# A change to a kernel

A Trainium2 kernel in raw Bass. Each change is traced through the code before it is run; then its result is given, and at the end why.

## The kernel

This version passes the check below. Parts that the changes do not touch are left out, as marked.

~~~python
from contextlib import ExitStack
import concourse.bass as bass
from concourse import mybir
F32 = mybir.dt.float32
F32R = mybir.dt.float32r
BF16 = mybir.dt.bfloat16
I32 = mybir.dt.int32
U32 = mybir.dt.uint32
ALU = mybir.AluOpType
ACT = mybir.ActivationFunctionType
AX_X = mybir.AxisListType.X
P = 128
# ... lines 13 to 20 left out
def program(nc, x, W, gate_w, wg, wu, wd, W_qkv, W_out, b_out, ln_g, ln_b, out):
    z = Names()
    z.B, z.L, z.D = x.shape
    z.E, _, z.DE = wg.shape
    z.KD = z.D // P
# ... lines 26 to 28 left out
    z.REGION = z.B * z.L + P
    z.SLOTS = z.TILES + z.E
# ... lines 31 to 33 left out
    z.sorted_dram = nc.dram_tensor("sorted_rows", (z.E * z.REGION, z.D), F32)
    z.expert_dram = nc.dram_tensor("expert_rows", (z.SLOTS * P, z.D), F32)
    with ExitStack() as whole:
        def sb(name, shape, dt=F32):
            return whole.enter_context(nc.sbuf_tensor(name, shape, dt))
# ... lines 39 to 43 left out
        z.ident = sb("ident", [P, P])
# ... lines 45 to 47 left out
        z.before = sb("before", [P, P], BF16)
# ... lines 49 to 66 left out
def scope(nc, ctx):
    def sb(name, shape, dt=F32):
        return ctx.enter_context(nc.sbuf_tensor(name, shape, dt))
    def ps(name, shape):
        return ctx.enter_context(nc.psum_tensor(name, shape, F32))
    def sems(names):
        return {n: ctx.enter_context(nc.semaphore(n)) for n in names.split()}
    return sb, ps, sems
def prologue(nc, z, W, gate_w, W_qkv, W_out, b_out, ln_g, ln_b):
    KD, D, E, DE, NK, NV = z.KD, z.D, z.E, z.DE, z.NK, z.NV
    with ExitStack() as ctx:
        sb, ps, sems = scope(nc, ctx)
# ... lines 79 to 97 left out
        block = ctx.enter_context(nc.Block())
        @block.sync
        def _(sp):
            sp.dma_start(w_s[:], W.rearrange("(k p) n -> p k n", p=P)).then_inc(g["w_loaded"], 16)
            sp.dma_start(gate_s[:], gate_w).then_inc(g["gate_loaded"], 16)
            sp.dma_start(w2_s[:], W_qkv.rearrange("(k p) n -> p k n", p=P)).then_inc(g["w2_loaded"], 16)
            sp.dma_start(wo_s[:], W_out.rearrange("(k p) n -> p k n", p=P)).then_inc(g["wo_loaded"], 16)
            for dst, src in ((z.bout, b_out), (lng_s, ln_g), (lnb_s, ln_b)):
                sp.dma_start(dst[:], src.partition_broadcast(P)).then_inc(g["rows_loaded"], 16)
            sp.wait_ge(g["rows_loaded"], 48)
        @block.gpsimd
        def _(pool):
            nc.gpsimd.memset(z.ident[:], 0.0).then_inc(g["blank"], 1)
            nc.gpsimd.memset(tri_s[:], 1.0).then_inc(g["blank"], 1)
            nc.gpsimd.memset(z.causal[:], 0.0).then_inc(g["blank"], 1)
            nc.gpsimd.memset(col_s[:], 0.0).then_inc(g["blank"], 1)
            pool.wait_ge(g["blank"], 4)
            nc.gpsimd.affine_select(out=z.ident[:], in_=z.ident[:], compare_op=ALU.not_equal, fill=1.0, base=0,
                                    pattern=[[-1, P]], channel_multiplier=1).then_inc(g["consts"], 1)
            nc.gpsimd.affine_select(out=tri_s[:], in_=tri_s[:], compare_op=ALU.is_gt, fill=0.0, base=0,
                                    pattern=[[1, P]], channel_multiplier=-1).then_inc(g["consts"], 1)
            nc.gpsimd.affine_select(out=z.causal[:], in_=z.causal[:], compare_op=ALU.is_ge, fill=MASKED, base=0,
                                    pattern=[[-1, P]], channel_multiplier=1).then_inc(g["consts"], 1)
            nc.gpsimd.memset(col_s[0:1, D:D + 1], 1.0).then_inc(g["consts"], 1)
            nc.gpsimd.memset(ones_s[:], 1.0).then_inc(g["consts"], 1)
            nc.gpsimd.iota(ids[:], pattern=[[1, z.SLOTS]], base=0, channel_multiplier=0).then_inc(g["consts"], 1)
            nc.gpsimd.iota(pid[:], pattern=[[0, 1]], base=0, channel_multiplier=1).then_inc(g["consts"], 1)
            nc.gpsimd.memset(z.neg_half[:], -0.5).then_inc(g["placed"], 1)
            nc.gpsimd.memset(z.eps[:], LN_EPS).then_inc(g["placed"], 1)
            for e in range(E):
                nc.gpsimd.memset(z.first_rank[:, :, e:e + 1], float(E - e)).then_inc(g["placed"], 1)
                nc.gpsimd.memset(z.region0[:, e:e + 1], float(e * z.REGION)).then_inc(g["placed"], 1)
                nc.gpsimd.memset(z.next_row[:, e:e + 1], float(e * z.REGION)).then_inc(g["placed"], 1)
            nc.gpsimd.memset(z.place[:, z.TILES:], 0.0).then_inc(g["placed"], 1)
            pool.wait_ge(g["placed"], 3 + 3 * E)
        @block.tensor
        def _(pe):
            pe.wait_ge(g["consts"], 7)
            pe.wait_ge(g["gate_loaded"], 16)
            for k in range(KD):
                t = nc.tensor.transpose(gate_ps[:, k, 0:E], gate_s[:, k * P:(k + 1) * P], z.ident[0:E, 0:E])
            t.then_inc(g["gate_turned"], 1)
            pe.wait_ge(g["w2_loaded"], 16)
            pe.wait_ge(g["wo_loaded"], 16)
            for m, src in enumerate((w2_s[:, :, 0:D], w2_s[:, :, D:2 * D], w2_s[:, :, 2 * D:3 * D], wo_s[:, :, :])):
                for k in range(KD):
                    for j in range(KD):
                        t = nc.tensor.transpose(turn_ps[:, m, k, j * P:(j + 1) * P], src[:, j, k * P:(k + 1) * P], z.ident[:])
                t.then_inc(g["turned_ready"], 1)
            pe.wait_ge(g["turned_copied"], 4)
            for m, (a, b) in enumerate(((0, 1), (2, 3))):
                for j in range(KD):
                    for k in range(KD):
                        t = nc.tensor.matmul(fold_ps[:, m, j, :], turned[:, a, k, j * P:(j + 1) * P], turned[:, b, k, :],
                                             start=(k == 0), stop=(k == KD - 1))
                t.then_inc(g["folded_ready"], 1)
        @block.scalar
        def _(act):
            for m in range(4):
                act.wait_ge(g["turned_ready"], m + 1)
                nc.scalar.activation(turned[:, m], turn_ps[:, m], ACT.Copy).then_inc(g["turned_copied"], 1)
            for m, dst in enumerate((z.wqk, z.wvo)):
                act.wait_ge(g["folded_ready"], m + 1)
                nc.scalar.activation(dst[:], fold_ps[:, m], ACT.Copy).then_inc(g["folded_copied"], 1)
            act.wait_ge(g["folded_copied"], 2)
        @block.vector
        def _(dve):
            dve.wait_ge(g["w_loaded"], 16)
            nc.vector.tensor_copy(kg_s[:, :, 0:D], w_s[:, :, D:2 * D]).then_inc(g["staged"], 1)
            nc.vector.tensor_copy(v_s[:, :, 0:D], w_s[:, :, 2 * D:3 * D]).then_inc(g["staged"], 1)
            nc.vector.memset(v_s[:, :, D:NV], 0.0).then_inc(g["staged"], 1)
            dve.wait_ge(g["gate_turned"], 1)
            nc.vector.tensor_copy(kg_s[:, :, D:NK], gate_ps[:, :, 0:E]).then_inc(g["staged"], 1)
            dve.wait_ge(g["staged"], 4)
            pairs = ((z.wq, w_s[:, :, 0:D]), (z.wkg, kg_s[:]), (z.wv, v_s[:]))
            for dst, src in pairs:
                nc.vector.tensor_copy(dst[:, 0], src).then_inc(g["rounded"], 1)
            for i, (dst, src) in enumerate(pairs):
                dve.wait_ge(g["rounded"], i + 1)
                nc.vector.tensor_tensor(dst[:, 1], src, dst[:, 0].bitcast(F32), ALU.subtract).then_inc(g["split"], 1)
            dve.wait_ge(g["consts"], 7)
            for dst, src in ((z.ones_r, ones_s), (z.ones_b, ones_s), (z.sum_col, col_s), (z.before, tri_s),
                             (z.slot_id, ids), (z.row_id, pid)):
                nc.vector.tensor_copy(dst[:], src[:]).then_inc(g["split"], 1)
            dve.wait_ge(g["rows_loaded"], 48)
            nc.vector.tensor_scalar(z.lng_half[:], lng_s[:], 0.5, None, ALU.mult).then_inc(g["split"], 1)
            nc.vector.tensor_scalar(z.lnb_half[:], lnb_s[:], 0.5, None, ALU.mult).then_inc(g["split"], 1)
            dve.wait_ge(g["split"], 11)
def spread(nc, dve, g, buf, b, rows, D):
    dve.wait_ge(g["stats_done"], rows * b + rows)
    st = buf.stats
    nc.vector.tensor_tensor(buf.pair[:], st[:, :, 1:3], st[:, :, 4:6], ALU.add).then_inc(g["halves_met"], 1)
    nc.vector.tensor_tensor(buf.diff[:], st[:, :, 1], st[:, :, 4], ALU.subtract).then_inc(g["halves_met"], 1)
    dve.wait_ge(g["halves_met"], 2 * b + 2)
    nc.vector.tensor_scalar(buf.mean[:], buf.pair[:, :, 0], 0.5, None, ALU.mult).then_inc(g["mean_ready"], 1)
    nc.vector.scalar_tensor_tensor(buf.diff2[:], buf.diff[:], 0.25, buf.diff[:], ALU.mult, ALU.mult).then_inc(g["diff_squared"], 1)
    dve.wait_ge(g["diff_squared"], b + 1)
    nc.vector.scalar_tensor_tensor(buf.var[:], buf.pair[:, :, 1], 1.0 / D, buf.diff2[:], ALU.mult, ALU.add).then_inc(g["var_ready"], 1)
# ... lines 196 to 199 left out
def first_layer(nc, z):
    B, KD, D, E, NK, NV = z.B, z.KD, z.D, z.E, z.NK, z.NV
    with ExitStack() as ctx:
        sb, ps, sems = scope(nc, ctx)
# ... lines 204 to 213 left out
        norm.pair = sb("pair", [P, CPB * CT, 2])
# ... lines 215 to 240 left out
        g = sems("stats_done halves_met mean_ready diff_squared var_ready eps_added rstd_ready xn_ready xn_rounded xn_split t_ready t_rounded t_split "
# ... lines 242 to 245 left out
        xa_loaded = [ctx.enter_context(nc.semaphore(f"xa_loaded{h}")) for h in range(CPB)]
        scattered = [ctx.enter_context(nc.semaphore(f"scattered{h}")) for h in range(CPB)]
        block = ctx.enter_context(nc.Block())
# ... lines 249 to 256 left out
        def _(sp):
            for h in range(CPB):
                sp.dma_start(xa[:, h], z.x_rows[h]).then_inc(xa_loaded[h], 16)
            with sp.Fori(1, B) as b:
                for h in range(CPB):
                    sp.wait_ge(g["xn_ready"], CPB * b - CPB + h + 1)
                    sp.dma_start(xa[:, h], z.x_rows[CPB * b + h]).then_inc(xa_loaded[h], 16)
            sp.wait_ge(xa_loaded[CPB - 1], 16 * B)
        @block.tensor
        def _(pe):
            def turn(b, h, reused):
                pe.wait_ge(g["xn_ready"], CPB * b + h + 1)
                if reused:
                    pe.wait_ge(g["q_full"], KD * (CPB * b - CPB + h + 1))
                for k in range(KD):
                    for t in range(CT):
                        i = nc.tensor.transpose(wide[:, h, k, t * P:(t + 1) * P], xn[:, h, t, k * P:(k + 1) * P], z.ident[:])
                i.then_inc(g["t_ready"], 1)
# ... lines 275 to 288 left out
            def keys(b, h, before):
                pe.wait_ge(g["t_split"], CPB * b + h + 1)
                for t in range(CT):
                    if before[t] is not None:
# ... lines 293 to 339 left out
            turn(0, 0, False)
            turn(0, 1, False)
# ... lines 342 to 348 left out
            with pe.Fori(1, B) as b:
                turn(b, 0, True)
                sums(b - 1, 1)
                turn(b, 1, True)
# ... lines 353 to 367 left out
        @block.scalar
        def _(act):
            def round_turned(b, h):
                act.wait_ge(g["t_ready"], CPB * b + h + 1)
                nc.scalar.activation(xt2[:, h, 0], wide[:, h], ACT.Copy).then_inc(g["t_rounded"], 1)
            def round_sums(b):
                act.wait_ge(g["m_done"], CPB * b + CPB)
                nc.scalar.activation(m2[:, 0], m_ps[:], ACT.Copy).then_inc(g["m_rounded"], 1)
                nc.scalar.activation(ks2[:, 0], ks_ps[:, 0:D], ACT.Copy).then_inc(g["m_rounded"], 1)
# ... lines 377 to 384 left out
            def round_kv(b):
                for j in range(KD):
                    act.wait_ge(g["kv_ready"], KD * b + j + 1)
                    nc.scalar.activation(kv2[:, 0, j, :], kv_slot(j)[:, 0:NV], ACT.Copy).then_inc(g["kv_rounded"], 1)
            def round_xn(b, h):
                act.wait_ge(g["xn_ready"], CPB * b + h + 1)
                act.wait_ge(g["m_done"], CPB * b)
                nc.scalar.activation(xn2[:, h, 0], xn[:, h], ACT.Copy).then_inc(g["xn_rounded"], 1)
            def round_keys(b, h):
                act.wait_ge(g["k_full"], CT * (CPB * b + h + 1))
                nc.scalar.activation(k2[:, h, 0], kf[:, h], ACT.Copy).then_inc(g["k_rounded"], 1)
            def round_q(b, h):
                act.wait_ge(g["q_full"], KD * (CPB * b + h + 1))
                nc.scalar.activation(qt2[:, h, 0], qf[:, h], ACT.Copy).then_inc(g["q_rounded"], 1)
            def scale_rows(b, h):
                for t in range(CT):
                    act.wait_ge(g["zinv_ready"], CT * (CPB * b + h) + t + 1)
                    nc.scalar.activation(z.res[:, bass.ds(CT * CPB * b + CT * h + t, 1), :], v_slot(h, t)[:, 0:D].unsqueeze(1),
                                         ACT.Copy, scale=zinv[:, h, t:t + 1]).then_inc(g["rows_ready"], 1)
# ... lines 404 to 415 left out
            with act.Fori(1, B) as b:
# ... lines 417 to 436 left out
        @block.vector
        def _(dve):
# ... lines 439 to 444 left out
            def norm_apply(b, h, reused):
                dve.wait_ge(g["rstd_ready"], b + 1)
                if reused:
                    dve.wait_ge(scattered[h], 16 * CT * b)
                    dve.wait_ge(g["xn_split"], CPB * b - CPB + h + 1)
                for t in range(CT):
                    n = h * CT + t
                    i = nc.vector.tensor_scalar(xn[:, h, t, :], xa[:, h, t, :], norm.mean[:, n:n + 1], rstd[:, n:n + 1],
                                                ALU.subtract, ALU.mult)
# ... lines 454 to 461 left out
            def keys(b, h):
                for t in range(CT):
# ... lines 464 to 467 left out
                    nc.vector.scalar_tensor_tensor(kf[:, h, t, :], k_slot(h, t)[:, 0:D], 0.0, kf[:, h, t, :], ALU.max, ALU.add).then_inc(g["k_full"], 1)
                    nc.vector.tensor_copy(logit[:, h, t, :], k_slot(h, t)[:, D:NK]).then_inc(g["k_read"], 1)
            def q(b, h):
                for j in range(KD):
# ... lines 472 to 475 left out
                    nc.vector.scalar_tensor_tensor(qf[:, h, j, :], wide[:, h, j, :], 0.0, qf[:, h, j, :], ALU.max, ALU.add).then_inc(g["q_full"], 1)
# ... lines 477 to 480 left out
            def route(b, h):
# ... lines 482 to 487 left out
                nc.vector.tensor_tensor(tied[:, h], tied[:, h], z.first_rank[:], ALU.mult).then_inc(g["ties_ranked"], 1)
# ... lines 489 to 493 left out
                nc.vector.tensor_copy(z.chosen[:, bass.ds(CT * CPB * b + CT * h, CT), :], pick[:, h]).then_inc(g["pick_kept"], 1)
            def place(b, h):
# ... lines 496 to 498 left out
                if not (isinstance(b, int) and b == 0 and h == 0):
                    dve.wait_ge(g["base_moved"], c - 1)
                nc.vector.tensor_tensor(row[:, h], o[:, 0:CT * E].rearrange("p (t e) -> p t e", e=E),
                                        z.next_row[:].unsqueeze(1).to_broadcast([P, CT, E]), ALU.add).then_inc(g["row_based"], 1)
                dve.wait_ge(g["row_based"], c)
                nc.vector.tensor_tensor(z.next_row[:], o[:, CT * E:CT * E + E], z.next_row[:], ALU.add).then_inc(g["base_moved"], 1)
                nc.vector.tensor_tensor(row[:, h], row[:, h], pick[:, h], ALU.mult).then_inc(g["row_masked"], 1)
                dve.wait_ge(g["row_masked"], c)
                nc.vector.tensor_reduce(row_f[:, h], row[:, h], AX_X, ALU.add).then_inc(g["row_found"], 1)
                dve.wait_ge(g["row_found"], c)
                nc.vector.tensor_copy(row_u[:, h], row_f[:, h]).then_inc(g["row_ready"], 1)
                nc.vector.tensor_copy(z.place[:, bass.ds(CT * CPB * b + CT * h, CT)], row_f[:, h]).then_inc(g["row_kept"], 1)
            def divisors(b, h):
                for t in range(CT):
                    n = CT * (CPB * b + h) + t + 1
                    dve.wait_ge(g["v_ready"], n)
                    nc.vector.tensor_scalar(zsum[:, h, t:t + 1], v_slot(h, t)[:, D:D + 1], Z_EPS, 2.0, ALU.add, ALU.mult).then_inc(g["zsum_ready"], 1)
# ... lines 516 to 553 left out
            with dve.Fori(1, LAST) as b:
# ... lines 555 to 561 left out
            nc.vector.tensor_scalar(pad_f[:], z.next_row[:], z.row_id[:, 0:1], None, ALU.add).then_inc(g["pads_based"], 1)
# ... lines 563 to 565 left out
        @block.gpsimd
        def _(pool):
            def norm_scale(b):
                pool.wait_ge(g["var_ready"], b + 1)
                nc.gpsimd.tensor_tensor(var_eps[:], norm.var[:], z.eps[:], ALU.add).then_inc(g["eps_added"], 1)
# ... lines 571 to 583 left out
            def scatter(b, h):
                for t in range(CT):
                    nc.gpsimd.indirect_dma_start(
                        out=z.sorted_dram.ap(), out_offset=bass.IndirectOffsetOnAxis(ap=row_u[:, h, t:t + 1], axis=0),
# ... lines 588 to 599 left out
                scatter(b, 1)
                split_q(b, 1)
            norm_scale(0)
            with pool.Fori(0, LAST) as b:
                body(b, True)
            nc.gpsimd.memset(zeros[:], 0.0).then_inc(g["zeroed"], 1)
            body(LAST, False)
            pool.wait_ge(g["pads_ready"], 1)
            pool.wait_ge(g["zeroed"], 1)
            for e in range(E):
                nc.gpsimd.indirect_dma_start(
                    out=z.sorted_dram.ap(), out_offset=bass.IndirectOffsetOnAxis(ap=pad_u[:, e:e + 1], axis=0),
                    in_=zeros[:], in_offset=None).then_inc(g["pads_stored"], 16)
            for h in range(CPB):
                pool.wait_ge(scattered[h], 16 * CT * B)
# ... lines 615 to 620 stand in the diff
        wdn = sb("wdn", [DE, E, D])
        held = sb("held", [P, E])
        held_i = sb("held_i", [P, E], I32)
        tiles_i = sb("tiles_i", [P, E], I32)
        tiles = sb("tiles", [P, E])
        ends = sb("ends", [P, E])
        starts = sb("starts", [P, E])
        moved = sb("moved", [P, E])
        one_col = sb("one_col", [P, E])
        past = sb("past", [P, SLOTS, E])
        past_end = sb("past_end", [P, SLOTS, E])
        owner = sb("owner", [P, SLOTS])
        start = sb("start", [P, SLOTS])
        within = sb("within", [P, SLOTS])
        real = sb("real", [P, SLOTS])
        row_a = sb("row_a", [P, SLOTS])
        row_b = sb("row_b", [P, SLOTS])
        owner_c = sb("owner_c", [P, SLOTS])
        row_i = sb("row_i", [P, SLOTS], I32)
# ... lines 640 to 664 stand in the diff
                for half, src in ((0, wg), (1, wu)):
                    sp.dma_start(wgu[:, k, :, half * DE:(half + 1) * DE],
# ... lines 667 to 705 stand in the diff
                if reused:
# ... lines 707 to 714 stand in the diff
                pe.wait_ge(g["hid_ready"], n + 1)
                if reused:
# ... lines 717 to 781 stand in the diff
            def link(ins):
                nonlocal count
                count += 1
                ins.then_inc(g["step"], 1)
                dve.wait_ge(g["step"], count)
            link(nc.vector.tensor_tensor(held[:], z.next_row[:], z.region0[:], ALU.subtract))
            link(nc.vector.tensor_scalar(held[:], held[:], float(P - 1), None, ALU.add))
            link(nc.vector.tensor_copy(held_i[:], held[:]))
            link(nc.vector.tensor_scalar(tiles_i[:], held_i[:], P.bit_length() - 1, None, ALU.arith_shift_right))
            link(nc.vector.tensor_copy(tiles[:], tiles_i[:]))
            link(nc.vector.memset(one_col[:], 1.0))
            link(nc.vector.tensor_tensor_scan(ends[:], one_col[:], tiles[:], 0.0, ALU.mult, ALU.add))
            link(nc.vector.tensor_tensor(starts[:], ends[:], tiles[:], ALU.subtract))
            shape = [P, SLOTS, E]
            link(nc.vector.tensor_tensor(past[:], ends[:].unsqueeze(1).to_broadcast(shape), z.slot_id[:].unsqueeze(2).to_broadcast(shape), ALU.is_le))
            link(nc.vector.tensor_reduce(owner[:], past[:], AX_X, ALU.add))
            link(nc.vector.tensor_tensor(past_end[:], past[:], ends[:].unsqueeze(1).to_broadcast(shape), ALU.mult))
            link(nc.vector.tensor_reduce(start[:], past_end[:], AX_X, ALU.max))
            link(nc.vector.tensor_tensor(within[:], z.slot_id[:], start[:], ALU.subtract))
            link(nc.vector.tensor_scalar(real[:], owner[:], float(E), None, ALU.is_lt))
            link(nc.vector.tensor_scalar(row_a[:], owner[:], float(z.REGION), float(-(E - 1) * z.REGION), ALU.mult, ALU.add))
            link(nc.vector.scalar_tensor_tensor(row_b[:], within[:], float(P), row_a[:], ALU.mult, ALU.add))
            link(nc.vector.tensor_tensor(row_b[:], row_b[:], real[:], ALU.mult))
            link(nc.vector.tensor_scalar(row_b[:], row_b[:], float((E - 1) * z.REGION), None, ALU.add))
            link(nc.vector.tensor_scalar(owner_c[:], owner[:], float(E - 1), None, ALU.min))
            link(nc.vector.tensor_copy(row_i[:], row_b[:]))
            nc.vector.tensor_copy(owner_i[:], owner_c[:]).then_inc(g["tables_ready"], 1)
            link(nc.vector.scalar_tensor_tensor(moved[:], starts[:], float(P), z.region0[:], ALU.mult, ALU.subtract))
            link(nc.vector.tensor_tensor(shift_all[:], z.chosen[:], moved[:].unsqueeze(1).to_broadcast([P, z.TILES, E]), ALU.mult))
            link(nc.vector.tensor_reduce(shift[:], shift_all[:], AX_X, ALU.add))
# ... lines 812 to 833 stand in the diff
    with ExitStack() as ctx:
        sb, ps, sems = scope(nc, ctx)
        xin = sb("xin", [P, CPB, CT, D])
        moe = sb("moe", [P, CPB, CT, D])
        gather_u = sb("gather_u", [P, CPB, CT], U32)
        norm = Names()
        norm.stats = sb("stats2", [P, CPB * CT, 6])
        norm.pair = sb("pair2", [P, CPB * CT, 2])
        norm.diff = sb("diff2", [P, CPB * CT])
        norm.diff2 = sb("diff_sq2", [P, CPB * CT])
        norm.mean = sb("mean2", [P, CPB * CT])
        norm.var = sb("var2", [P, CPB * CT])
        var_eps = sb("var_eps2", [P, CPB * CT])
        rstd = sb("rstd2", [P, CPB * CT])
# ... lines 848 to 864 left out
        th = sb("th2", [P, CPB, CT, D])
# ... lines 866 to 869 left out
        g = sems("index_ready moe_scaled x1_ready stats_done halves_met mean_ready diff_squared var_ready eps_added rstd_ready var_scaled var_scaled2 neps_added "
                 "nrstd_ready xn_ready t_ready t_copied q_ready q_copied v_ready v_copied s_ready s_masked top_found "
                 "top_ready p_ready pt_ready pt_copied att_ready z_scaled z_ready z_tanh gate_ready total_based inv_ready "
                 "att_scaled gated out_ready")
        per_half = lambda name: [ctx.enter_context(nc.semaphore(f"{name}{h}")) for h in range(CPB)]
        x_loaded, moe_loaded, out_stored = per_half("x_loaded"), per_half("moe_loaded"), per_half("out_stored")
        block = ctx.enter_context(nc.Block())
        LAST = B - 1
        tiles = lambda b, h, t=0, n=CT: z.res[:, bass.ds(CT * CPB * b + CT * h + t, n), :]
        @block.sync
        def _(sp):
            def load(b, h):
                sp.dma_start(xin[:, h], z.x_rows[CPB * b + h]).then_inc(x_loaded[h], 16)
            def store(b, h):
                sp.wait_ge(g["out_ready"], CPB * b + h + 1)
                sp.dma_start(z.out_rows[CPB * b + h], att[:, h]).then_inc(out_stored[h], 16)
            load(0, 0)
            load(0, 1)
            with sp.Fori(0, LAST) as b:
                for h in range(CPB):
                    sp.wait_ge(g["x1_ready"], CPB * b + h + 1)
                    load(b + 1, h)
                store(b, 0)
                store(b, 1)
            store(LAST, 0)
            store(LAST, 1)
            for h in range(CPB):
                sp.wait_ge(out_stored[h], 16 * B)
        @block.tensor
        def _(pe):
            W0, W1 = 0, 1
            def turn(b, h, before):
                pe.wait_ge(g["xn_ready"], CPB * b + h + 1)
                if before is not None:
                    pe.wait_ge(*before)
                for k in range(KD):
                    for t in range(CT):
                        i = nc.tensor.transpose(wide[:, W0, k, t * P:(t + 1) * P], xn[:, h, t, k * P:(k + 1) * P], z.ident[:])
                i.then_inc(g["t_ready"], 1)
            def q(b, h, slot, before):
                pe.wait_ge(g["t_copied"], CPB * b + h + 1)
# ... lines 911 to 924 left out
            def scores(b, h):
                pe.wait_ge(g["q_copied"], CPB * b + h + 1)
                pe.wait_ge(g["s_masked"], CPB * b - CPB + h + 1 if not isinstance(b, int) else max(CPB * b - CPB + h + 1, 0))
# ... lines 928 to 932 left out
            def turn_probs(b, h):
                pe.wait_ge(g["p_ready"], CT * (CPB * b + h + 1))
                for t in range(CT):
                    i = nc.tensor.transpose(pt_ps[:, h, t, :], pr[:, h, t, :], z.ident[:])
# ... lines 937 to 945 left out
            turned = lambda b, h: (g["t_copied"], CPB * b + h + 1)
# ... lines 947 to 958 left out
            turn(0, 0, None)
            turn(0, 1, turned(0, 0))
            rest(0)
            with pe.Fori(1, B) as b:
                turn(b, 0, v_read(b - 1, 1))
                turn_probs(b - 1, 1)
                attend(b - 1, 1, W1, att_read(b - 1, 0))
                turn(b, 1, turned(b, 0))
# ... lines 967 to 969 left out
        @block.scalar
        def _(act):
            def copy_turned(b, h):
                act.wait_ge(g["t_ready"], CPB * b + h + 1)
                nc.scalar.activation(xt[:, h], wide[:, 0], ACT.Copy).then_inc(g["t_copied"], 1)
            def copy_q(b, h):
                act.wait_ge(g["q_ready"], CPB * b + h + 1)
                nc.scalar.activation(qt[:, h], wide[:, 1 - h], ACT.Copy).then_inc(g["q_copied"], 1)
            def exp(b, h):
                act.wait_ge(g["top_ready"], CPB * b + h + 1)
                for t in range(CT):
                    nc.scalar.activation(pr[:, h, t, :], sm[:, h, t, :], ACT.Exp, bias=ntop[:, h, t:t + 1], scale=SCALE,
                                         accum_out=total[:, h, t:t + 1]).then_inc(g["p_ready"], 1)
            def copy_probs(b, h):
                act.wait_ge(g["pt_ready"], CPB * b + h + 1)
                nc.scalar.activation(prt[:, h], pt_ps[:, h], ACT.Copy).then_inc(g["pt_copied"], 1)
            def tanh(b, h):
                act.wait_ge(g["z_ready"], CPB * b + h + 1)
                nc.scalar.activation(th[:, h], zg[:, h], ACT.Tanh).then_inc(g["z_tanh"], 1)
            def body(b, first):
                copy_turned(b, 0)
                if not first:
                    copy_probs(b - 1, 1)
                copy_turned(b, 1)
                copy_q(b, 0)
                copy_q(b, 1)
                tanh(b, 0)
                exp(b, 0)
                exp(b, 1)
                copy_probs(b, 0)
                tanh(b, 1)
            body(0, True)
            with act.Fori(1, B) as b:
                body(b, False)
            copy_probs(LAST, 1)
        @block.vector
        def _(dve):
            def index(b, h):
                nc.vector.tensor_copy(gather_u[:, h], z.place[:, bass.ds(CT * CPB * b + CT * h, CT)]).then_inc(g["index_ready"], 1)
            def first_result(b, h):
# ... lines 1010 to 1012 left out
                nc.vector.tensor_tensor(moe[:, h], moe[:, h], tiles(b, h), ALU.mult).then_inc(g["moe_scaled"], 1)
                dve.wait_ge(g["moe_scaled"], c)
                nc.vector.tensor_tensor(tiles(b, h), moe[:, h], xin[:, h], ALU.add).then_inc(g["x1_ready"], 1)
# ... lines 1016 to 1021 left out
            def norm_apply(b, h):
                dve.wait_ge(g["rstd_ready"], b + 1)
                for t in range(CT):
                    n = h * CT + t
                    i = nc.vector.tensor_scalar(xn[:, h, t, :].unsqueeze(1), tiles(b, h, t, 1), norm.mean[:, n:n + 1], rstd[:, n:n + 1],
                                                ALU.subtract, ALU.mult)
                i.then_inc(g["xn_ready"], 1)
            def scale_gate(b, h, reused):
                if reused:
# ... lines 1031 to 1033 left out
                for t in range(CT):
                    n = h * CT + t
                    i = nc.vector.scalar_tensor_tensor(zg[:, h, t, :], xn[:, h, t, :], rstd_n[:, n:n + 1], z.lng_half[:], ALU.mult, ALU.mult)
                i.then_inc(g["z_scaled"], 1)
            def mask(b, h):
                c = CPB * b + h + 1
                dve.wait_ge(g["s_ready"], c)
                nc.vector.tensor_tensor(sm[:, h], s_ps[:, h], z.causal[:].unsqueeze(1).to_broadcast([P, CT, P]), ALU.add).then_inc(g["s_masked"], 1)
# ... lines 1042 to 1044 left out
                nc.vector.tensor_scalar(ntop[:, h], top[:, h], -SCALE, None, ALU.mult).then_inc(g["top_ready"], 1)
# ... lines 1046 to 1048 left out
            def gate(b, h):
                dve.wait_ge(g["z_tanh"], CPB * b + h + 1)
                nc.vector.scalar_tensor_tensor(zg[:, h], th[:, h], 1.0, zg[:, h], ALU.add, ALU.mult).then_inc(g["gate_ready"], 1)
            def attend(b, h):
                c = CPB * b + h + 1
                dve.wait_ge(g["p_ready"], CT * c)
                nc.vector.tensor_scalar(total_eps[:, h], total[:, h], Z_EPS, None, ALU.add).then_inc(g["total_based"], 1)
# ... lines 1056 to 1060 left out
                for t in range(CT):
                    o = wide[:, 1, t // 2, (t % 2) * D:(t % 2 + 1) * D]
                    nc.vector.scalar_tensor_tensor(att[:, h, t, :], o, inv[:, h, t:t + 1], z.bout[:], ALU.mult, ALU.add).then_inc(g["att_scaled"], 1)
                dve.wait_ge(g["att_scaled"], CT * c)
                dve.wait_ge(g["gate_ready"], c)
                nc.vector.tensor_tensor(att[:, h], att[:, h], zg[:, h], ALU.mult).then_inc(g["gated"], 1)
            def body(b, first, more):
                if not first:
                    attend(b - 1, 1)
                scale_gate(b, 0, not first)
                scale_gate(b, 1, not first)
# ... lines 1072 to 1078 left out
                gate(b, 0)
# ... lines 1080 to 1083 left out
                gate(b, 1)
# ... lines 1085 to 1092 left out
            with dve.Fori(2, LAST) as b:
# ... lines 1094 to 1096 left out
        @block.gpsimd
        def _(pool):
            def indexed(b, h):
                pool.wait_ge(g["index_ready"], CPB * b + h + 1)
            def gather(b, h):
                for t in range(CT):
                    nc.gpsimd.indirect_dma_start(
                        out=moe[:, h, t, :], out_offset=None, in_=z.expert_dram.ap(),
                        in_offset=bass.IndirectOffsetOnAxis(ap=gather_u[:, h, t:t + 1], axis=0)).then_inc(moe_loaded[h], 16)
            def norm_scale(b):
                pool.wait_ge(g["var_ready"], b + 1)
                var = norm.var[:]
                nc.gpsimd.tensor_tensor(var_eps[:], var, z.eps[:], ALU.add).then_inc(g["eps_added"], 1)
# ... lines 1110 to 1112 left out
                nc.gpsimd.tensor_tensor(var_n[:], var, rstd[:], ALU.mult).then_inc(g["var_scaled"], 1)
                pool.wait_ge(g["var_scaled"], b + 1)
                nc.gpsimd.tensor_tensor(var_n2[:], var_n[:], rstd[:], ALU.mult).then_inc(g["var_scaled2"], 1)
                pool.wait_ge(g["var_scaled2"], b + 1)
                nc.gpsimd.tensor_tensor(var_n_eps[:], var_n2[:], z.eps[:], ALU.add).then_inc(g["neps_added"], 1)
                pool.wait_ge(g["neps_added"], b + 1)
                nc.gpsimd.tensor_tensor(rstd_n[:], var_n_eps[:], z.neg_half[:], ALU.pow).then_inc(g["nrstd_ready"], 1)
            def shift_gate(b, h):
                pool.wait_ge(g["z_scaled"], CPB * b + h + 1)
                nc.gpsimd.tensor_tensor(zg[:, h], zg[:, h], z.lnb_half[:].unsqueeze(1).to_broadcast([P, CT, D]), ALU.add).then_inc(g["z_ready"], 1)
            def result(b, h):
                pool.wait_ge(g["gated"], CPB * b + h + 1)
                nc.gpsimd.tensor_tensor(att[:, h], att[:, h], tiles(b, h), ALU.add).then_inc(g["out_ready"], 1)
            def body(b, first, more):
                if not first:
# ... lines 1128 to 1145 left out
            with pool.Fori(1, LAST) as b:
# ... lines 1147 to 1166 left out
~~~

## The check

Each version is built for the chip and then run in the instruction-level simulator with its race detector on. The run must end, and the outputs must be finite and agree with the reference within bounds. A version can fail by a data race, a semaphore race, a deadlock, NaN or inf, wrong values, a read of memory that it has not written, or a refusal by the build. The simulator fills memory that was never written with NaN and refuses most reads of bytes that still belong to an earlier tile.

## Change 1, to the kernel above

~~~diff
--- before.py
+++ after.py
@@ -615,6 +615,10 @@
             pool.wait_ge(g["pads_stored"], 16 * E)
 def experts(nc, z, wg, wu, wd):
     KD, D, E, DE, SLOTS = z.KD, z.D, z.E, z.DE, z.SLOTS
+    QUAD = 4
+    PAIRS = SLOTS // 2
+    ROUNDS = PAIRS // QUAD
+    assert PAIRS == ROUNDS * QUAD
     with ExitStack() as ctx:
         sb, ps, sems = scope(nc, ctx)
         wgu = sb("wgu", [P, KD, E, 2 * DE])
@@ -640,25 +644,34 @@
         owner_i = sb("owner_i", [P, SLOTS], I32)
         shift_all = sb("shift_all", [P, z.TILES, E])
         shift = sb("shift", [P, z.TILES])
-        xg = sb("xg", [P, 2, 2, D])
-        xgt = sb("xgt", [P, 2, KD, 2, P])
+        xg = sb("xg", [P, QUAD, 2, D])
+        xgt = sb("xgt", [P, QUAD, KD, 2, P])
         gate = sb("gate", [P, 2, 2, DE])
         hid = sb("hid", [P, 2, 2, DE])
         hidt = sb("hidt", [DE, 2, 2, P])
         th = sb("th", [P, 2, 2, D])
-        y = sb("y", [P, 2, 2, D])
+        y = sb("y", [P, QUAD, 2, D])
         t_ps = ps("t_ps", [P, 2, KD, 2, P])
         gu_ps = ps("gu_ps", [P, 2, 512])
         ht_ps = ps("ht_ps", [P, 2, 512])
         y_ps = ps("y_ps", [P, 2, 2, D])
         g = sems("weights_loaded step tables_ready t_ready t_copied gu_ready gate_relu squared hid_ready ht_ready ht_copied y_ready y_tanh "
                  "silu_ready")
-        loaded = [ctx.enter_context(nc.semaphore(f"loaded{i}")) for i in range(2)]
-        stored = [ctx.enter_context(nc.semaphore(f"stored{i}")) for i in range(2)]
+        loaded = [[ctx.enter_context(nc.semaphore(f"loaded{u}_{i}")) for i in range(QUAD)] for u in range(2)]
+        stored = [ctx.enter_context(nc.semaphore(f"stored{i}")) for i in range(QUAD)]
         block = ctx.enter_context(nc.Block())
-        PAIRS = SLOTS // 2
-        assert PAIRS % 2 == 0
         y_rows = z.expert_dram.ap().rearrange("(n u p) d -> n p u d", u=2, p=P)
+        def load(eng, n, i, u):
+            first = eng.value_load(row_i[0:1, bass.ds(n * 2 + u, 1)], min_val=0, max_val=E * z.REGION - P)
+            eng.dma_start(xg[:, i, u, :], z.sorted_dram.ap()[bass.ds(first, P), :]).then_inc(loaded[u][i], 16)
+        def load_again(eng, n, i, u):
+            eng.wait_ge(g["t_ready"], n + i - QUAD + 1)
+            load(eng, n + i, i, u)
+        def load_first(eng, u):
+            for i in range(QUAD):
+                load(eng, i, i, u)
+            for i in range(QUAD):
+                load_again(eng, QUAD, i, u)
         @block.sync
         def _(sp):
             for k in range(KD):
@@ -667,39 +680,43 @@
                                  src[:, k * P:(k + 1) * P, :].rearrange("e p d -> p e d")).then_inc(g["weights_loaded"], 16)
             sp.dma_start(wdn[:], wd.rearrange("e d h -> d e h")).then_inc(g["weights_loaded"], 16)
             sp.wait_ge(g["tables_ready"], 1)
-            def load(n, i):
-                for u in range(2):
-                    first = sp.value_load(row_i[0:1, bass.ds(n * 2 + u, 1)], min_val=0, max_val=E * z.REGION - P)
-                    if u == 0:
-                        sp.wait_ge(g["t_ready"], n - 1)
-                    sp.dma_start(xg[:, i, u, :], z.sorted_dram.ap()[bass.ds(first, P), :]).then_inc(loaded[i], 16)
-            for i in range(2):
-                for u in range(2):
-                    first = sp.value_load(row_i[0:1, 2 * i + u:2 * i + u + 1], min_val=0, max_val=E * z.REGION - P)
-                    sp.dma_start(xg[:, i, u, :], z.sorted_dram.ap()[bass.ds(first, P), :]).then_inc(loaded[i], 16)
-            with sp.Fori(1, PAIRS // 2) as two:
-                n = two * 2
-                for i in range(2):
-                    load(n + i, i)
-                for i in range(2):
-                    sp.wait_ge(g["silu_ready"], n - 2 + i + 1)
-                    sp.dma_start(y_rows[n - 2 + i], y[:, i]).then_inc(stored[i], 16)
-            for i in range(2):
-                sp.wait_ge(g["silu_ready"], PAIRS - 2 + i + 1)
-                sp.dma_start(y_rows[PAIRS - 2 + i], y[:, i]).then_inc(stored[i], 16)
-            for i in range(2):
-                sp.wait_ge(stored[i], 16 * (PAIRS // 2))
+            def store(n, i):
+                sp.wait_ge(g["silu_ready"], n + i + 1)
+                sp.dma_start(y_rows[n + i], y[:, i]).then_inc(stored[i], 16)
+            load_first(sp, 0)
+            with sp.Fori(0, ROUNDS - 2) as r:
+                for i in range(QUAD + 1):
+                    if i < QUAD:
+                        load_again(sp, r * QUAD + 2 * QUAD, i, 0)
+                    if i == QUAD:
+                        store(r * QUAD, i - 2)
+                        store(r * QUAD, i - 1)
+                    elif i >= 2:
+                        store(r * QUAD, i - 2)
+            for n in range(PAIRS - 2 * QUAD, PAIRS, QUAD):
+                for i in range(QUAD):
+                    store(n, i)
+            for i in range(QUAD):
+                sp.wait_ge(stored[i], 16 * ROUNDS)
+        @block.gpsimd
+        def _(pool):
+            pool.wait_ge(g["tables_ready"], 1)
+            load_first(pool, 1)
+            with pool.Fori(0, ROUNDS - 2) as r:
+                for i in range(QUAD):
+                    load_again(pool, r * QUAD + 2 * QUAD, i, 1)
         @block.tensor
         def _(pe):
             pe.wait_ge(g["tables_ready"], 1)
             pe.wait_ge(g["weights_loaded"], 16 * (2 * KD + 1))
             def turn(n, i, reused):
-                pe.wait_ge(loaded[i], (n - i) * 16 + 32)
+                for u in range(2):
+                    pe.wait_ge(loaded[u][i], (n - i) * (16 // QUAD) + 16)
                 if reused:
                     pe.wait_ge(g["t_copied"], n - 1)
                 for k in range(KD):
                     for u in range(2):
-                        t = nc.tensor.transpose(t_ps[:, i, k, u, :], xg[:, i, u, k * P:(k + 1) * P], z.ident[:])
+                        t = nc.tensor.transpose(t_ps[:, i % 2, k, u, :], xg[:, i, u, k * P:(k + 1) * P], z.ident[:])
                 t.then_inc(g["t_ready"], 1)
             def gate_up(n, i, e, reused):
                 pe.wait_ge(g["t_copied"], n + 1)
@@ -707,8 +724,8 @@
                     pe.wait_ge(g["hid_ready"], n - 1)
                 for u in range(2):
                     for k in range(KD):
-                        m = nc.tensor.matmul(gu_ps[:, i, u * 2 * DE:(u + 1) * 2 * DE], xgt[:, i, k, u, :],
-                                             wgu[:, k, bass.ds(e[u], 1), :].rearrange("p a f -> p (a f)"),
+                        m = nc.tensor.matmul(gu_ps[:, i % 2, u * 2 * DE:(u + 1) * 2 * DE], xgt[:, i, k, u, :],
+                                             wgu[:, k, bass.ds(e[i][u], 1), :].rearrange("p a f -> p (a f)"),
                                              start=(u == 0 and k == 0), stop=(k == KD - 1), skip_group_check=True)
                 m.then_inc(g["gu_ready"], 1)
             def hidden_ready(n, reused):
@@ -717,65 +734,84 @@
                     pe.wait_ge(g["ht_copied"], n - 1)
             def turn_hidden(n, i):
                 for u in range(2):
-                    t = nc.tensor.transpose(ht_ps[0:DE, i, u * P:(u + 1) * P], hid[:, i, u, :], z.ident[:])
+                    t = nc.tensor.transpose(ht_ps[0:DE, i % 2, u * P:(u + 1) * P], hid[:, i % 2, u, :], z.ident[:])
                 t.then_inc(g["ht_ready"], 1)
             def down(n, i, e, reused):
                 pe.wait_ge(g["ht_copied"], n + 1)
                 if reused:
                     pe.wait_ge(g["silu_ready"], n - 1)
                 for u in range(2):
-                    m = nc.tensor.matmul(y_ps[:, i, u, :], hidt[:, i, u, :],
-                                         wdn[:, bass.ds(e[u], 1), :].rearrange("p a h -> p (a h)"),
+                    m = nc.tensor.matmul(y_ps[:, i % 2, u, :], hidt[:, i % 2, u, :],
+                                         wdn[:, bass.ds(e[i][u], 1), :].rearrange("p a h -> p (a h)"),
                                          start=(u == 0), stop=True, skip_group_check=True)
                 m.then_inc(g["y_ready"], 1)
-            def owners(n):
-                return [pe.value_load(owner_i[0:1, bass.ds(n * 2 + u, 1)], min_val=0, max_val=E - 1) for u in range(2)]
-            def two_pairs(n, first, last):
-                e = [owners(n + i) for i in range(2)]
-                for i in range(2):
-                    gate_up(n + i, i, e[i], not first)
-                for i in range(2):
-                    hidden_ready(n + i, not first)
+            def four_pairs(n, first, last):
+                e = [[pe.value_load(owner_i[0:1, bass.ds((n + i) * 2 + u, 1)], min_val=0, max_val=E - 1) for u in range(2)]
+                     for i in range(QUAD)]
+                up = lambda i: gate_up(n + i, i, e, not first or i >= 2)
+                dn = lambda i: down(n + i, i, e, not first or i >= 2)
+                def turns(i):
+                    hidden_ready(n + i, not first or i >= 2)
                     if not last:
-                        turn(n + 2 + i, i, True)
+                        turn(n + QUAD + i, i, True)
                     turn_hidden(n + i, i)
-                for i in range(2):
-                    down(n + i, i, e[i], not first)
-            turn(0, 0, False)
-            turn(1, 1, False)
-            two_pairs(0, True, False)
-            with pe.Fori(1, PAIRS // 2 - 1) as two:
-                two_pairs(two * 2, False, False)
-            two_pairs(PAIRS - 2, False, True)
+                up(0)
+                up(1)
+                turns(0)
+                up(2)
+                turns(1)
+                dn(0)
+                up(3)
+                turns(2)
+                dn(1)
+                turns(3)
+                dn(2)
+                dn(3)
+            for i in range(QUAD):
+                turn(i, i, i >= 2)
+            four_pairs(0, True, False)
+            with pe.Fori(1, ROUNDS - 1) as r:
+                four_pairs(r * QUAD, False, False)
+            four_pairs(PAIRS - QUAD, False, True)
         @block.scalar
         def _(act):
-            def copy_turned(n, i):
+            def copy_turned(n, i, reused):
                 act.wait_ge(g["t_ready"], n + 1)
-                if not isinstance(n, int):
-                    act.wait_ge(g["gu_ready"], n - 1)
-                nc.scalar.activation(xgt[:, i], t_ps[:, i], ACT.Copy).then_inc(g["t_copied"], 1)
+                if reused:
+                    act.wait_ge(g["gu_ready"], n - QUAD + 1)
+                nc.scalar.activation(xgt[:, i], t_ps[:, i % 2], ACT.Copy).then_inc(g["t_copied"], 1)
             def relu(n, i):
                 act.wait_ge(g["gu_ready"], n + 1)
-                o = gu_ps[:, i, 0:4 * DE].rearrange("p (u f) -> p u f", u=2)
-                nc.scalar.activation(gate[:, i], o[:, :, 0:DE], ACT.Relu).then_inc(g["gate_relu"], 1)
+                o = gu_ps[:, i % 2, 0:4 * DE].rearrange("p (u f) -> p u f", u=2)
+                nc.scalar.activation(gate[:, i % 2], o[:, :, 0:DE], ACT.Relu).then_inc(g["gate_relu"], 1)
             def copy_hidden(n, i):
                 act.wait_ge(g["ht_ready"], n + 1)
-                nc.scalar.activation(hidt[:, i], ht_ps[0:DE, i, 0:2 * P].rearrange("p (u t) -> p u t", u=2), ACT.Copy).then_inc(g["ht_copied"], 1)
+                nc.scalar.activation(hidt[:, i % 2], ht_ps[0:DE, i % 2, 0:2 * P].rearrange("p (u t) -> p u t", u=2), ACT.Copy).then_inc(g["ht_copied"], 1)
             def tanh(n, i):
                 act.wait_ge(g["y_ready"], n + 1)
-                nc.scalar.activation(th[:, i], y_ps[:, i], ACT.Tanh, scale=0.5).then_inc(g["y_tanh"], 1)
-            def two_pairs(n, last):
-                for f in (relu, copy_turned, copy_hidden, tanh):
-                    for i in range(2):
-                        if f is not copy_turned:
-                            f(n + i, i)
-                        elif not last:
-                            f(n + 2 + i, i)
-            copy_turned(0, 0)
-            copy_turned(1, 1)
-            with act.Fori(0, PAIRS // 2 - 1) as two:
-                two_pairs(two * 2, False)
-            two_pairs(PAIRS - 2, True)
+                nc.scalar.activation(th[:, i % 2], y_ps[:, i % 2], ACT.Tanh, scale=0.5).then_inc(g["y_tanh"], 1)
+            def four_pairs(n, last):
+                def turns(i):
+                    if not last:
+                        copy_turned(n + QUAD + i, i, True)
+                    copy_hidden(n + i, i)
+                relu(n, 0)
+                relu(n + 1, 1)
+                turns(0)
+                relu(n + 2, 2)
+                turns(1)
+                tanh(n, 0)
+                relu(n + 3, 3)
+                turns(2)
+                tanh(n + 1, 1)
+                turns(3)
+                tanh(n + 2, 2)
+                tanh(n + 3, 3)
+            for i in range(QUAD):
+                copy_turned(i, i, False)
+            with act.Fori(0, ROUNDS - 1) as r:
+                four_pairs(r * QUAD, False)
+            four_pairs(PAIRS - QUAD, True)
         @block.vector
         def _(dve):
             count = 0
@@ -812,22 +848,26 @@
             link(nc.vector.tensor_tensor(z.place[:, 0:z.TILES], z.place[:, 0:z.TILES], shift[:], ALU.add))
             def hidden(n, i):
                 dve.wait_ge(g["gate_relu"], n + 1)
-                o = gu_ps[:, i, 0:4 * DE].rearrange("p (u f) -> p u f", u=2)
-                nc.vector.scalar_tensor_tensor(hid[:, i], o[:, :, 0:DE], 0.0, gate[:, i], ALU.max, ALU.mult).then_inc(g["squared"], 1)
+                o = gu_ps[:, i % 2, 0:4 * DE].rearrange("p (u f) -> p u f", u=2)
+                nc.vector.scalar_tensor_tensor(hid[:, i % 2], o[:, :, 0:DE], 0.0, gate[:, i % 2], ALU.max, ALU.mult).then_inc(g["squared"], 1)
                 dve.wait_ge(g["squared"], n + 1)
-                nc.vector.tensor_tensor(hid[:, i], o[:, :, DE:2 * DE], hid[:, i], ALU.mult).then_inc(g["hid_ready"], 1)
-            def silu(n, i):
+                nc.vector.tensor_tensor(hid[:, i % 2], o[:, :, DE:2 * DE], hid[:, i % 2], ALU.mult).then_inc(g["hid_ready"], 1)
+            def silu(n, i, reused):
                 dve.wait_ge(g["y_tanh"], n + 1)
-                dve.wait_ge(stored[i], (n - i) * 8)
-                nc.vector.scalar_tensor_tensor(y[:, i], th[:, i], 1.0, y_ps[:, i], ALU.add, ALU.mult).then_inc(g["silu_ready"], 1)
-            def pair(n):
-                for f in (hidden, silu):
-                    for i in range(2):
-                        f(n + i, i)
-            pair(0)
-            with dve.Fori(1, PAIRS // 2) as two:
-                n = two * 2
-                pair(n)
+                if reused:
+                    dve.wait_ge(stored[i], (n - i) * (16 // QUAD))
+                nc.vector.scalar_tensor_tensor(y[:, i], th[:, i % 2], 1.0, y_ps[:, i % 2], ALU.add, ALU.mult).then_inc(g["silu_ready"], 1)
+            def four_pairs(n, reused):
+                hidden(n, 0)
+                hidden(n + 1, 1)
+                hidden(n + 2, 2)
+                silu(n, 0, reused)
+                hidden(n + 3, 3)
+                for i in range(1, QUAD):
+                    silu(n + i, i, reused)
+            four_pairs(0, False)
+            with dve.Fori(1, ROUNDS) as r:
+                four_pairs(r * QUAD, True)
 def second_layer(nc, z):
     B, KD, D = z.B, z.KD, z.D
     SCALE = float(D) ** -0.5
~~~

### Trace

1. Hunks in order.
   - New constants: QUAD=4, ROUNDS=PAIRS//4, and an assert that ROUNDS is exact; PAIRS=SLOTS//2 moves up.
   - `xg`, `xgt` and `y` grow from 2 to 4 slots. `loaded` becomes [u][i], 8 semaphores. `stored` becomes 4.
   - Helpers `load`, `load_again`, `load_first` serve SP for u=0 and a new Pool body for u=1.
   - SP: new store order, with the last two rounds stored after the loop.
   - PE: `turn`, `gate_up`, `turn_hidden` and `down` use PSUM slot i%2. `four_pairs` interleaves them.
   - ACT: `copy_turned` takes `reused`, and the order is new.
   - DVE: `silu` waits on `stored` only when reused, and the order is new.

2. Shape. Each PSUM tensor keeps two slots, so bank use is unchanged. `wide[:, 1, t // 2, (t % 2) * D:...]` fits CT=4, D=256, KD=2. SBUF then grows by 4 KiB each for `xg`, `xgt` and `y`, 12 KiB per partition. The declarations that would complete the total are left out, as are the input sizes. With TILES=8B the assert needs E to be a multiple of 8; E is not printed. Both stay open, with no sign against them.

3. Are the tables complete before Pool reads them? `row_i` is written by a `link` whose wait DVE passes before `owner_i` increments `tables_ready`. Pool waits for `tables_ready` 1. The rows in `sorted_dram` were finished in the earlier block by waits on `scattered` and `pads_stored`. The new source read is covered.

4. Load coverage. `load_first` loads pairs 0..3, then 4..7 after `t_ready` 1..4. Trip r loads pair 4r+8+i after `t_ready >= 4r+i+5`. At r=0, i=0, pair 8 waits for 5, so pair 4 has been turned. At r=3, i=2, pair 22 waits for 19, the turn of pair 18. The last trip is r=ROUNDS-3, loading up to 4·ROUNDS-1 = PAIRS-1. Nothing is skipped, and each overwrite of `xg[:, i, u]` follows the transpose increment of that slot's former pair.

5. Can a wait on `loaded` be met by a different DMA? PE waits for (n-i)*4+16: 16 for pair 0, 32 for pair 4, 48 for pair 8. Each [u][i] semaphore has one issuer. The next load on it waits for `t_ready`, which PE raises after passing the previous `loaded` wait. So only one DMA is in flight per semaphore. The Trainium skill's DMA page asks for one semaphore per in-flight slot, which is met even though SP and Pool finish independently.

6. `t_ps[:, i % 2]`. Turn 2 waits `t_copied` 1 and turn 3 waits 2. Turn n+4 waits n+3, the copy of pair n+2, which had the same bank. `xgt[:, i]` for pair n+4 waits `gu_ready` n+1, so gate_up n has completed its read. Initial copies 0..3 hit fresh slots.

7. `gu_ps`, `gate`, `hid`. up(2) at n=0 passes `reused` True and waits `hid_ready` 1, so pair 0's relu and both DVE reads are done. relu 2 follows `gu_ready` 3, so `gate` slot 0 is free. Is `hid` slot 0 free when hidden(2) writes it? hidden(2) needs `gate_relu` 3, hence `gu_ready` 3. up(2) sits after turns(0), which holds turn_hidden(0). The Trainium skill's TensorE page says matmuls complete in program order and that a transpose is a matmul mode, so the read is over. Likewise up(3) follows turns(1), and the next round's up(0) and up(1) follow turns(2) and turns(3).

8. `ht_ps`, `hidt`. turns(2) waits `ht_copied` n+1, so the bank is free. copy_hidden(n+2) overwrites `hidt` slot 0 after `ht_ready` n+3. turn_hidden(n+2) is issued after dn(0), so down n has finished reading. turns(3) follows dn(1), and the next turns(0) and turns(1) follow dn(2) and dn(3).

9. `y_ps`, `th`, `y`. dn(2) waits `silu_ready` n+1, so pair n is out of `y_ps` slot 0. tanh(n+2) needs `y_ready` n+3 and therefore the same silu, which frees `th`. silu in round r waits `stored[i] >= 16r`: 16 for pairs 4..7, 32 for pairs 8..11. Only one store per slot is outstanding, since the next store needs the silu that passed this wait.

10. Does the interleaving lock up? One middle round at n:
   - PE up0 and up1 need copies from the previous round. ACT relu0 and relu1 feed DVE hidden0 and hidden1.
   - turns(0) needs `t_copied` n+3, already met. up2 follows, and ACT copies n+4 and hidden 0, then relu2.
   - turns(1) needs `t_copied` n+4, met by the previous round. dn0 needs `silu_ready` n-1. tanh0 releases silu0.
   - up3 needs `hid_ready` n+2. relu3 comes after tanh0, whose dn0 precedes up3. DVE hidden3 follows silu0.
   - turns(2) needs `t_copied` n+5; dn1 releases tanh1; turns(3) needs n+6, produced in ACT turns(2). dn2 and dn3 wait for silu n and n+1.
   Every wait points backwards.

11. SP in that cycle. In trip r, load i=2 waits `t_ready` 4r+7 before store(4r). Pair 4r+6 is turned in PE turns(2) of round r, which needs hidden 2 and dn0. silu of pair 4r needs only the stores of trip r-1. Load i=3 waits for the turn of pair 4r+7, which needs hidden3 after silu0; silu0 again depends only on trip r-1. Pairs 4r+4..4r+7 were loaded in trip r-1 (or in `load_first`). Then stores 2 and 3 go out. Pool waits only on `t_ready`. No cycle forms.

12. Ends. The SP loop stores pairs up to 4(ROUNDS-3)+3 = PAIRS-9, and the tail stores PAIRS-8..PAIRS-1 in order. silu PAIRS-4 needs the store of PAIRS-8, which comes earlier in the tail. The final wait of 16*ROUNDS on each `stored` equals ROUNDS stores. PE rounds are 0, 1..ROUNDS-2, last; ACT has ROUNDS-1 loop rounds plus the last; DVE has 1+(ROUNDS-1). All agree.

13. Builder matters. PE holds eight owner values per round where four stood before; the register limit is not stated. A plain same-dtype DMA from Pool is an allowed software-generated one.

14. Weighing. No ordering fault was found. The riskiest new access is Pool's load of `xg[:, i, 1]` beside PE, closed by `eng.wait_ge(g["t_ready"], n + i - QUAD + 1)` and the separate `loaded[u][i]`. Remaining risk lies in the unprinted sizes (E, SBUF total) and in registers. The forecast is a pass.

Verdict before the run: it passes the check (chance of passing: 84 in 100).

### Result

The version passed the check.

## Why change 1 passed

A near version deadlocked:

~~~text
DeadlockException: Deadlock detected!
simulate(): machine quiescent with 11 timeline(s) still parked — deadlock:
  Core 0: PE waits for SP, SP waits for DVE, DVE waits for ACT, ACT waits for PE.
  The program has branches, so an instruction said to be still to come may never run.
  Core 0: PE is stuck at I-2490 (EventSemaphore, just before kernel.py:709): loaded0_1 (Sem188) is 16 and must be >= 32. SP I-2032 (DMACopy, kernel.py:666) would add 16, but comes 8 instructions after I-4627, where SP is stuck.
[cut]
~~~

From that version to this one:

~~~diff
--- before.py
+++ after.py
@@ -665,4 +665,12 @@
             first = eng.value_load(row_i[0:1, bass.ds(n * 2 + u, 1)], min_val=0, max_val=E * z.REGION - P)
             eng.dma_start(xg[:, i, u, :], z.sorted_dram.ap()[bass.ds(first, P), :]).then_inc(loaded[u][i], 16)
+        def load_again(eng, n, i, u):
+            eng.wait_ge(g["t_ready"], n + i - QUAD + 1)
+            load(eng, n + i, i, u)
+        def load_first(eng, u):
+            for i in range(QUAD):
+                load(eng, i, i, u)
+            for i in range(QUAD):
+                load_again(eng, QUAD, i, u)
         @block.sync
         def _(sp):
@@ -676,13 +684,17 @@
                 sp.wait_ge(g["silu_ready"], n + i + 1)
                 sp.dma_start(y_rows[n + i], y[:, i]).then_inc(stored[i], 16)
-            for i in range(QUAD):
-                load(sp, i, i, 0)
-            with sp.Fori(0, ROUNDS - 1) as r:
+            load_first(sp, 0)
+            with sp.Fori(0, ROUNDS - 2) as r:
+                for i in range(QUAD + 1):
+                    if i < QUAD:
+                        load_again(sp, r * QUAD + 2 * QUAD, i, 0)
+                    if i == QUAD:
+                        store(r * QUAD, i - 2)
+                        store(r * QUAD, i - 1)
+                    elif i >= 2:
+                        store(r * QUAD, i - 2)
+            for n in range(PAIRS - 2 * QUAD, PAIRS, QUAD):
                 for i in range(QUAD):
-                    sp.wait_ge(g["t_ready"], r * QUAD + i + 1)
-                    load(sp, r * QUAD + QUAD + i, i, 0)
-                    store(r * QUAD, i)
-            for i in range(QUAD):
-                store(PAIRS - QUAD, i)
+                    store(n, i)
             for i in range(QUAD):
                 sp.wait_ge(stored[i], 16 * ROUNDS)
@@ -690,10 +702,8 @@
         def _(pool):
             pool.wait_ge(g["tables_ready"], 1)
-            for i in range(QUAD):
-                load(pool, i, i, 1)
-            with pool.Fori(0, ROUNDS - 1) as r:
+            load_first(pool, 1)
+            with pool.Fori(0, ROUNDS - 2) as r:
                 for i in range(QUAD):
-                    pool.wait_ge(g["t_ready"], r * QUAD + i + 1)
-                    load(pool, r * QUAD + QUAD + i, i, 1)
+                    load_again(pool, r * QUAD + 2 * QUAD, i, 1)
         @block.tensor
         def _(pe):
~~~

The fragile place is SP's queue, which carries both the u=0 loads and the stores. A store waits `silu_ready`, and that wait blocks every load behind it.

In the near version, SP's trip 0 ran load 4, `store(0, 0)`, load 5. Its first store needs silu of pair 0, hence tanh 0 and `dn(0)`. PE issues `dn(0)` only after `turns(1)`, which turns pair 5. That turn waits for 5-1 = 4, times 4, plus 16 = 32 on `loaded0_1`, which the message reports at 16. The load that would raise it lay behind the blocked store. This is the printed cycle PE, SP, DVE, ACT, PE.

Now `load_first(sp, 0)` issues pairs 0..7 before any store, so load 5 waits only for `t_ready` 2. Trip r loads pairs 4r+8..4r+11, one round ahead. `elif i >= 2` puts three of these loads before store 4r. The latest of the three waits `t_ready` 4r+7, reached in PE's `turns(2)` of round r. That needs no store later than trip r-1. Load 4r+11 waits for the turn of 4r+7, which needs hidden 3, queued after silu 4r, and that silu again needs only an earlier store.

The deciding rule comes from the code and the message: a blocked wait on an engine's queue holds back what follows it.

The trace in hindsight. The forecast was right. Step 11 decided it: it walked SP's mixed queue and showed that pairs 4r+4..4r+7 are loaded a trip earlier and that silu 4r needs only trip r-1's stores. Steps 4, 9 and 12 recount correctly.

Step 10 has one slip: "turns(3) needs n+6, produced in ACT turns(2)". Count n+6 of `t_copied` is the copy of pair n+5, made in ACT `turns(1)`; `turns(2)` produces n+7. The wait is met earlier, so the conclusion stands.

Step 2 inferred CT, D, KD and TILES, whose values are not printed, and left the SBUF total and E open; step 13 left the register limit open. The pass settles that the assert, the space and the eight owner values got through the build for the check's shapes. A run on the chip is not run.

To carry over. When a pipeline is deepened and one queue issues both loads and stores, check for each store wait whether the consumer must first receive a load queued behind that store, and recount how many pairs ahead the loads run.
